# A change to a kernel

A Trainium2 kernel in raw Bass. Each change is traced through the code before it is run; then its result is given, and at the end why.

## The inputs

From the reference program:

~~~python
kernel_name = 'mk_xattn_seq_d4_seqx_r8_0d7540'
~~~

The reference program's inputs, by name, type and shape:

~~~text
x: float32 [8, 128, 128]
ctx_1024: float32 [8, 128, 128]
mask_BxS2_ff1: float32 [8, 128]
L0_xattn_wq: float32 [128, 128]
L0_xattn_wk: float32 [128, 128]
L0_xattn_wv: float32 [128, 128]
L0_xattn_wo: float32 [128, 128]
L0_xattn_bo: float32 [128]
L0_xattn_ln_gamma: float32 [128]
L0_xattn_ln_beta: float32 [128]
L1_xattn_wq: float32 [128, 1024]
L1_xattn_wk: float32 [128, 1024]
L1_xattn_wv: float32 [128, 1024]
L1_xattn_wo: float32 [1024, 128]
L1_xattn_norm_w: float32 [128]
L2_xattn_qkv_w: float32 [384, 128]
L2_xattn_sa_out_w: float32 [128, 128]
L2_xattn_sa_out_b: float32 [128]
L2_xattn_r_w1: float32 [128, 128]
L2_xattn_r_b1: float32 [128]
L2_xattn_r_w2: float32 [1, 128]
L2_xattn_r_b2: float32 [1]
L2_xattn_ca_in_w: float32 [384, 128]
L2_xattn_ca_in_b: float32 [384]
L2_xattn_ca_out_w: float32 [128, 128]
L2_xattn_ca_out_b: float32 [128]
L2_xattn_ff_w1: float32 [512, 128]
L2_xattn_ff_b1: float32 [512]
L2_xattn_ff_w2: float32 [128, 512]
L2_xattn_ff_b2: float32 [128]
L2_xattn_n1_g: float32 [128]
L2_xattn_n1_b: float32 [128]
L2_xattn_n2_g: float32 [128]
L2_xattn_n2_b: float32 [128]
L2_xattn_n3_g: float32 [128]
L2_xattn_n3_b: float32 [128]
L3_xattn_Wq: float32 [16, 128, 8]
L3_xattn_bq: float32 [16, 8]
L3_xattn_Wk: float32 [16, 128, 8]
L3_xattn_bk: float32 [16, 8]
L3_xattn_Wv: float32 [16, 128, 8]
L3_xattn_bv: float32 [16, 8]
L3_xattn_Wo: float32 [128, 128]
L3_xattn_bo: float32 [128]
L3_xattn_gamma: float32 [128]
L3_xattn_beta: float32 [128]
~~~

## The kernel

This version passes the check below. Parts that the changes do not touch are left out, as marked.

~~~python
from contextlib import ExitStack
import numpy as np
import concourse.bass as bass
from concourse import mybir
P = 128
B = 8
T = B * P
HALF = T // 2
PAIR = 2 * P
H = 16
E = 8
HD = 64
NT = H * HD // P
FF = 512
BLOCK = 64
G = 32
# ... lines 17 to 36 left out
N_MAT = _at
# ... lines 38 to 41 left out
def build(nc, xt_d, x_d, ctxt_d, mask_d, wmat_d, wcol_d, wrow_d, out_d):
    ctx = ExitStack()
    with ctx:
        def sb(name, shape, dt=F32):
            return ctx.enter_context(nc.sbuf_tensor(name, shape, dt))
        sems = {}
        def sem(name):
            if name not in sems:
                sems[name] = ctx.enter_context(nc.semaphore(name))
            return sems[name]
        wmat = sb("wmat", [P, N_MAT])
# ... lines 53 to 57 left out
        resid = sb("resid", [P, B, P])
        xn = sb("xn", [P, B, P])
        xnT = sb("xnT", [P, T])
        ctxT = sb("ctxT", [P, T])
        qT = sb("qT", [P, T])
        kT = sb("kT", [P, 2, T])
# ... lines 64 to 70 stand in the diff
        vpad = sb("vpad", [P, 2, 8, TWO])
        osum = sb("osum", [P, 2, PAIR])
        onorm = sb("onorm", [P, 2, P])
        onT = sb("onT", [P, 2, P])
        rsum = sb("rsum", [P, 2, H])
        maxs = sb("maxs", [P, 2, H])
        mres = sb("mres", [P, 2, 2, H])
# ... lines 78 to 80 left out
        stats = sb("stats", [P, B, 2])
        rstd = sb("rstd", [P, B])
# ... lines 83 to 95 left out
        identF = sb("identF", [P, P])
        identB = sb("identB", [P, P], BF16)
        causal = sb("causal", [P, 2, P], BF16)
        psum = ctx.enter_context(nc.psum_tensor("psum", [P, 8, 512], F32))
# ... lines 100 to 102 left out
        def bank(n, k=1):
            return psum[:, n, :] if k == 1 else psum[:, n:n + k, :].rearrange("p a n -> p (a n)")
        def mat(name):
            return wmat[:, MAT_AT[name][0]:MAT_AT[name][1]]
# ... lines 107 to 109 left out
        def row(name, n=1):
            i = ROWS.index(name)
            return wrow[:, i * P:(i + 1) * P].unsqueeze(1).broadcast_to([P, n, P])
        def tok(ap):
            return ap.rearrange("p (b t) -> p b t", t=P)
        def rg(j):
            return slice(G * j, G * j + G)
        def bt(b):
            return slice(b * P, b * P + P)
        class Layer:
# ... lines 120 to 129 left out
            def past(self, what, n):
                return sem(what), sum(self.PER[what][:self.at]) + n
        L0 = Layer("L0", 0, "0", E ** -0.5, vall, ctxT, ctxT)
        L2 = Layer("L2", 1, "2", P ** -0.5, vall, xnT, xnT)
# ... lines 134 to 161 left out
        FREED = {(0, 1): [(sem("kaug_out"), 1)],
                 (10, 1): [(sem("xnT_T2"), 2)], (11, 0): [L2.past("k_out", 2), L2.past("q_out", 2)],
                 (11, 1): [L2.past("v_out", 2)],
                 (13, 0): [LC.past("k_out", 1)], (13, 1): [LC.past("v_out", 1)],
                 (14, 0): [LC.past("k_out", 2)], (16, 0): [LC.past("v_out", 2)],
                 (17, 1): [L3.past("v_out", 1)], (18, 0): [L3.past("k_out", 1)],
                 (19, 1): [L3.past("v_out", 2)], (20, 0): [L3.past("k_out", 2)]}
        def freed(n, half, what, count):
            FREED.setdefault((n, half), []).append((what, count))
        for _n in range(B):
            if 2 <= _n <= 5:
# ... lines 173 to 178 stand in the diff
        freed(22, 1, sem("xnT_TF"), 1)
        freed(23, 0, sem("h_act"), 2)
        freed(23, 0, sem("h_dve"), 2)
        freed(23, 1, sem("ff_read"), 1)
        for _p in range(1, 4):
            freed(22 + 2 * _p, 0, sem("h_act"), 2 * _p + 2)
            freed(22 + 2 * _p, 0, sem("h_dve"), 2 * _p + 2)
            freed(22 + 2 * _p, 1, sem("ff_read"), _p + 1)
            if _p < 3:
                freed(23 + 2 * _p, 0, sem("xnT_T3"), _p + 1)
                freed(23 + 2 * _p, 1, *L3.past("q_out", _p + 1))
        freed(29, 0, sem("xnT_T3"), 4)
        freed(29, 1, *L3.past("q_out", 4))
        def S_ready(e, n, half):
# ... lines 193 to 195 left out
            if n == B:
                e.wait_ge(L1("exp_done"), 2 * B - 1 + half)
# ... lines 198 to 210 left out
                e.wait_ge(sem("exp_done"), 2 * n + half)
# ... lines 212 to 226 left out
        def pe_scores(e, n, half, m, mhalf):
# ... lines 228 to 257 left out
            if m is not None:
# ... lines 259 to 263 left out
                for i in range(4):
                    for a in range(2):
                        j = 2 * mhalf + a
                        mm = e.matmul(bank(4 + a)[:, bt(i)], sel[rg(j), i, :], mrow[rg(j), m % 2, :],
                                      start=False, stop=True, skip_group_check=True)
                mm.then_inc(sem("T_mm"), 1)
# ... lines 270 to 272 left out
        def pe_V(e, n):
            e.wait_ge(sem("exp_done"), 2 * n + 2)
            e.wait_ge(sem("vpad_in"), n + 1)
            if n >= 2:
                e.wait_ge(sem("z_read"), n - 1)
            if n == 0:
# ... lines 279 to 284 stand in the diff
                        pt = probs_of(n, half)[:, bt(2 * c + a)]
                        mm = e.matmul(o_bank(n)[rg(c), bt(half)], vpad[:, n % 2, 4 * half + c, G * a:G * a + G], pt,
                                      start=(a == 0), stop=(a == 1), skip_group_check=True)
            mm.then_inc(sem("V_mm"), 1)
        def pe_back(e, n):
            e.wait_ge(sem("osum"), n + 1)
            for half in range(2):
                mm = e.transpose(o_bank(n)[:, bt(2 + half)], osum[:, n % 2, bt(half)], identF[:, :])
            mm.then_inc(sem("back_mm"), 1)
        def pe_onT(e, n):
            e.wait_ge(sem("onorm"), n + 1)
            e.transpose(o_bank(n)[:, 0:P], onorm[:, n % 2, :], identF[:, :]).then_inc(sem("onT_mm"), 1)
        def pe_z(e, n):
            e.wait_ge(sem("onT"), n + 1)
            e.matmul(o_bank(n)[:, P:2 * P], onT[:, n % 2, :], mat(layer(n).o),
                     start=True, stop=True).then_inc(sem("z_mm"), 1)
        def pe_attn(e, steps, lo, hi, even, odd):
# ... lines 302 to 328 left out
             .then_inc(sem("exp_done"), 1)
        def act_osum(e, n):
            e.wait_ge(sem("V_mm"), n + 1)
            if n >= 2:
                e.wait_ge(sem("back_mm"), n - 1)
            e.copy(osum[:, n % 2, :], o_bank(n)[:, 0:PAIR]).then_inc(sem("osum"), 1)
        def act_onT(e, n):
            e.wait_ge(sem("onT_mm"), n + 1)
            if n >= 2:
                e.wait_ge(sem("z_mm"), n - 1)
            e.copy(onT[:, n % 2, :], o_bank(n)[:, 0:P]).then_inc(sem("onT"), 1)
        def act_attn(e, steps, lo, hi, even, odd):
            for s in steps:
                n1, n2, n3 = at(s - 1, lo, hi), at(s - 2, lo, hi), at(s - 3, lo, hi)
                if n3 is not None:
                    act_osum(e, n3)
                if n2 is not None:
                    act_exp(e, n2, 1)
                if n1 is not None:
                    act_mrow(e, n1)
                even(s)
                if n1 is not None:
                    act_exp(e, n1, 0)
                odd(s)
                if n3 is not None:
                    act_onT(e, n3)
# ... lines 355 to 379 left out
        def pool_attn(e, steps, lo, hi, extra):
            for s in steps:
                n, n1 = at(s, lo, hi), at(s - 1, lo, hi)
                if n1 is not None:
                    pool_v(e, n1)
                extra(s)
                if n is not None:
                    pool_split(e, n)
# ... lines 388 to 394 left out
        def dve_norm(e, n):
            o = o_bank(n)[:, PAIR:2 * PAIR].rearrange("p (h r) -> p h r", h=H)
            e.wait_ge(sem("back_mm"), n + 1)
            e.reciprocal(rsum[:, n % 2, :], o[:, :, ROW_SUM]).then_inc(sem("rsum"), 1)
            e.wait_ge(sem("rsum"), n + 1)
            if n >= 2:
                e.wait_ge(sem("onT_mm"), n - 1)
            e.tensor_tensor(onorm[:, n % 2, :].rearrange("p (h d) -> p h d", h=H), o[:, :, 0:E],
                            rsum[:, n % 2, :].unsqueeze(2).broadcast_to([P, H, E]), ALU.mult)\
             .then_inc(sem("onorm"), 1)
        def dve_z(e, n):
            L, b = layer(n), n % B
            e.wait_ge(sem("z_mm"), n + 1)
            e.wait_ge(sem(f"resid_{L.n}"), b // 4 + 1 if L in (L0, L2) else b // 2 + 1)
            e.tensor_tensor(x[:, b, :], o_bank(n)[:, P:2 * P], resid[:, b, :], ALU.add)\
             .then_inc(sem("z_read"), 1)
            dve_stats(e, L.n, b, sem("z_read"), n - b)
        def dve_stats(e, n, b, ready, past=0):
            e.wait_ge(ready, past + b + 1)
            e.bn_stats(stats6[:, b, :], x[:, b, :]).then_inc(sem(f"bn_{n}"), 1)
            e.wait_ge(sem(f"bn_{n}"), b + 1)
            e.bn_aggr(stats[:, b, :], stats6[:, b, :]).then_inc(sem(f"stats_{n}"), 1)
        def dve_attn(e, steps, lo, hi, even, odd):
            for s in steps:
                n, n3, n4 = at(s, lo, hi), at(s - 3, lo, hi), at(s - 4, lo, hi)
                if n is not None:
                    dve_max(e, n, 0)
                even(s)
                if n3 is not None:
                    dve_norm(e, n3)
                if n4 is not None:
                    dve_z(e, n4)
                if n is not None:
                    dve_max(e, n, 1)
                odd(s)
# ... lines 430 to 433 left out
        def pool_rstd(e, n, src, kind, eps, b0, nb):
            done = sem(f"rs_{n}")
            rs = rstd[:, b0:b0 + nb]
            count = 2 * (b0 // nb)
            e.wait_ge(sem(f"stats_{src}"), b0 + nb)
            if kind == "rms":
                e.wait_ge(sem(f"msq_{n}"), count + 2)
                var = meansq[:, b0:b0 + nb]
            else:
                var = stats[:, b0:b0 + nb, 1]
            e.tensor_scalar(rs, var, eps, None, ALU.add).then_inc(done, 1)
# ... lines 445 to 453 stand in the diff
        def dve_xn(e, n, kind, b0, nb):
            e.wait_ge(sem(f"rs_{n}"), 2 * (b0 // nb) + 2)
            for b in range(b0, b0 + nb):
                if kind == "rms":
                    e.tensor_scalar(xn[:, b, :], x[:, b, :], rstd[:, b:b + 1], None, ALU.mult)\
                     .then_inc(sem(f"xn_{n}"), 1)
                else:
                    e.tensor_scalar(xn[:, b, :], x[:, b, :], stats[:, b, 0:1], rstd[:, b:b + 1],
                                    ALU.subtract, ALU.mult).then_inc(sem(f"xn_{n}"), 1)
        def pe_turn(e, n, b0, nb, to, plain=False):
            if plain:
                e.wait_ge(sem("ff_read"), b0 // nb + 1)
            else:
                e.wait_ge(sem(f"xn_{n}"), b0 + nb)
            for b in range(nb):
                mm = e.transpose(bank(to)[:, bt(b)], (x if plain else xn)[:, b0 + b, :], identF[:, :])
            mm.then_inc(sem(f"turn_{n}"), 1)
        def act_turn(e, n, b0, nb, to, gain=None, bias=None):
            e.wait_ge(sem(f"turn_{n}"), b0 // nb + 1)
            e.activation(xnT[:, b0 * P:(b0 + nb) * P], bank(to)[:, 0:nb * P], ACT.Identity,
                         scale=col(gain) if gain else 1.0, bias=col(bias) if bias else 0.0)\
             .then_inc(sem(f"xnT_{n}"), 1)
        def pe_proj(e, L, name, b0, nb, to, c0=0):
            src = xnT if name == "q" else L.k_in
            for j in range(4):
                mm = e.matmul(bank(to)[rg(j), c0:c0 + nb * P], mat(L.q if name == "q" else L.k)[:, j::4],
                              src[:, b0 * P:(b0 + nb) * P], start=True, stop=True)
            mm.then_inc(sem(f"{name}_mm"), 1)
        def pe_v(e, L, g, to):
            for b in range(4):
                mm = e.matmul(bank(to)[:, bt(b)], L.v_in[:, bt(4 * g + b)], mat(L.v), start=True, stop=True)
            mm.then_inc(sem("v_mm"), 1)
        def act_proj(e, L, name, b0, nb, to, c0=0):
# ... lines 487 to 491 left out
        def act_v(e, L, g, to):
            e.wait_ge(*L.past("v_mm", g + 1))
            e.copy(L.vall[:, 4 * g:4 * g + 4, :], tok(bank(to))).then_inc(sem("v_out"), 1)
        def dve_v(e, L, g, to):
            e.wait_ge(*L.past("v_mm", g + 1))
            e.tensor_tensor(L.vall[:, 4 * g:4 * g + 4, :], tok(bank(to)), row(L.bv, 4), ALU.add)\
             .then_inc(sem("v_out"), 1)
        def dve_kept(e, name, g, src):
            out = qT if name == "q" else kT[:, L2.slot, :]
            e.tensor_tensor(
                out[:, g * HALF:(g + 1) * HALF].rearrange("p (b c t) -> p b c t", c=2, t=BLOCK),
                src.rearrange("p (b c t) -> p b c t", c=2, t=BLOCK),
                keep[:, :].unsqueeze(1).unsqueeze(3).broadcast_to([P, 4, 2, BLOCK]),
                ALU.mult).then_inc(sem(f"{name}_out"), 1)
        def send_rows(e, L, name, b0, nb, some=range(4)):
            e.wait_ge(*L.past(f"{name}_out", b0 // nb + 1))
            src = qT if name == "q" else kT[:, L.slot, :]
            to = qm if name == "q" else km[L.slot]
# ... lines 510 to 537 stand in the diff
            e.matmul(bank(to), ctxT[:, bt(c // 2)], mat("v1")[:, c % 2 * 512:(c % 2 + 1) * 512],
                     start=True, stop=True).then_inc(L1("v_mm"), 1)
# ... lines 540 to 579 stand in the diff
        def pe_out1(e, b, half):
# ... lines 581 to 642 stand in the diff
                e.wait_ge(L1("turn_mm"), 2 * b + half - 1)
            for s in range(8):
                ins = e.activation(probs[:, half, bt(s)], bank(2 * half, 2)[:, bt(s)],
                                   ACT.Exp, bias=maxs[:, b % 2, 8 * half + s:8 * half + s + 1])
            ins.then_inc(L1("exp_done"), 1)
        def act_pT1(e, b, half):
            e.wait_ge(L1("turn_mm"), 2 * b + half + 1)
            if b >= 1:
                e.wait_ge(L1("pv_mm"), 2 * b + half - 1)
# ... lines 652 to 704 stand in the diff
                e.wait_ge(sem("split_done"), B)
            e.tensor_reduce(maxs[:, b % 2, 8 * half:8 * half + 8],
                            bank(2 * half, 2).rearrange("p (h k) -> p h k", k=P), AX.X, ALU.max, negate=True)\
             .then_inc(L1("max_done"), 1)
        def dve_norm1(e, b, half):
# ... lines 710 to 713 left out
            e.wait_ge(L1("exp_done"), n)
            e.tensor_reduce(sums, p8, AX.X, ALU.add).then_inc(L1("sum"), 1)
            e.wait_ge(L1("sum"), n)
# ... lines 717 to 738 stand in the diff
                more(b, 1)
                if b + 1 < B:
                    dve_max1(e, b + 1, 1)
                more(b, 2)
        hT = mat("a1").rearrange("p (w c t) -> p w c t", w=2, c=4)
        def pe_f1(e, p):
            e.wait_ge(sem("xnT_TF"), p + 1)
            for c in range(4):
                mm = e.matmul(bank(c // 2)[:, c % 2 * PAIR:(c % 2 + 1) * PAIR], mat("f1")[:, bt(c)],
                              xnT[:, p * PAIR:(p + 1) * PAIR], start=True, stop=True)
                if c % 2:
                    mm.then_inc(sem("h_mm"), 1)
# ... lines 751 to 760 left out
        def pe_f2(e, p):
            e.wait_ge(sem("h_act"), 2 * p + 2)
            e.wait_ge(sem("h_dve"), 2 * p + 2)
            for b in range(2):
                for c in range(4):
                    mm = e.matmul(bank(2)[:, bt(b)], hT[:, p % 2, c, bt(b)], mat("f2")[:, bt(c)],
                                  start=(c == 0), stop=(c == 3))
            mm.then_inc(sem("f2_mm"), 1)
        def dve_ff(e, p):
            e.wait_ge(sem("f2_mm"), p + 1)
            e.wait_ge(sem("resid_FF"), p + 1)
            bs = slice(2 * p, 2 * p + 2)
            e.tensor_tensor(x[:, bs, :], tok(bank(2)[:, 0:PAIR]), resid[:, bs, :], ALU.add).then_inc(sem("ff_read"), 1)
        def free(e, s, odd):
            n = before(s + 1) if odd else before(s)
            e.wait_ge(sem("max_done"), 2 * n + 1 if odd else 2 * n + 2)
# ... lines 777 to 791 left out
            e.dma_start(wcol[:, :], wcol_d).then_inc(sem("in_cols"), 16)
            e.dma_start(x[:, :, :], x_d).then_inc(sem("in_x"), 16)
            e.dma_start(wrow[:, :], wrow_d.partition_broadcast(P)).then_inc(sem("in_rows"), 16)
            e.dma_start(wmat[:, c2:c3], wmat_d[:, c2:c3]).then_inc(sem("in_a1"), 16)
            e.dma_start(wmat[:, c3:N_MAT], wmat_d[:, c3:N_MAT]).then_inc(sem("in_w2"), 16)
# ... lines 797 to 821 left out
        def _(e):
# ... lines 823 to 827 left out
                            base=0, pattern=[[-1, P]], channel_multiplier=1).then_inc(sem("identF"), 1)
# ... lines 829 to 838 left out
            def extra0(s):
# ... lines 840 to 844 left out
                if s == 2:
                    e.wait_ge(sem("in_rows"), 16)
                    for g in range(2):
                        pool_resid(e, "L0", "bo_0", 4 * g, 4, "in_x", 16)
                if s in (3, 4, 5, 6):
# ... lines 850 to 868 stand in the diff
                    e.wait_ge(L1("s_mm"), 2 * B)
                    e.memset(km0[:, s - 8, :], 0.0).then_inc(sem("km0_zero"), 1)
                if 13 <= s <= 19 and s % 2:
                    pool_rstd(e, "TC", "L2", "ln", 1e-5, s - 13, 2)
# ... lines 873 to 886 left out
        def _(e):
            e.wait_ge(sem("identF"), 1)
# ... lines 889 to 905 left out
            for b in range(B):
                mm = e.transpose(kb[:, bt(b)], up[:, b, :], identB[:, :])
            mm.then_inc(sem("kaug_mm"), 1)
            e.wait_ge(sem("in_v1"), 16)
            e.wait_ge(*L0.past("v_out", 1))
            pe_v1(e, 0, v1_bank(0))
            e.wait_ge(*L0.past("k_out", 2))
            pe_v1(e, 1, v1_bank(1))
            e.wait_ge(*L0.past("q_out", 2))
            pe_v1(e, 2, v1_bank(2))
            e.wait_ge(*L0.past("v_out", 2))
# ... lines 917 to 919 left out
            def even0(s):
                if s == 1:
                    e.wait_ge(L1("v_out"), 3)
                    pe_v1(e, 6, v1_bank(6))
# ... lines 924 to 942 stand in the diff
                        e.wait_ge(L1("v_out"), c - 3)
                        pe_v1(e, c, v1_bank(c))
                if s == 1:
                    free(e, s, 1)
                    pe_v1(e, 7, v1_bank(7))
# ... lines 948 to 976 stand in the diff
                    pe_proj(e, L2, "k", 0, 4, 7)
                if (b, place) == (6, 0):
# ... lines 979 to 982 left out
                if (b, place) == (6, 1):
# ... lines 984 to 989 left out
                if (b, place) == (6, 4):
                    e.wait_ge(*L2.past("v_out", 1))
# ... lines 992 to 1025 left out
            def odd2(s):
# ... lines 1027 to 1040 left out
                if 14 <= s <= 20 and s % 2 == 0:
                    free(e, s, 1)
                    e.wait_ge(sem("xnT_TC"), (s - 14) // 2 + 1)
                    pe_proj(e, LC, "q", s - 14, 2, 0)
                if 22 <= s <= 28 and s % 2 == 0:
                    free(e, s, 1)
                    pe_f1(e, (s - 22) // 2)
                if 23 <= s <= 29 and s % 2:
# ... lines 1049 to 1055 stand in the diff
        @block.scalar
        def _(e):
            e.dma_start(mrows[:, :], mask_d.rearrange("(b t) -> b t", t=P)).then_inc(sem("in_mrows"), 16)
            e.dma_start(xnT[:, 0:HALF], xt_d[:, 0:HALF]).then_inc(sem("in_xT0"), 16)
            c0, c1, c2 = MAT_AT["v0"][0], MAT_AT["v1"][0], MAT_AT["a1"][0]
            e.dma_start(wmat[:, c0:c1], wmat_d[:, c0:c1]).then_inc(sem("in_v0"), 16)
            e.dma_start(wmat[:, c1:c2], wmat_d[:, c1:c2]).then_inc(sem("in_v1"), 16)
            e.dma_start(xnT[:, HALF:T], xt_d[:, HALF:T]).then_inc(sem("in_xT1"), 16)
# ... lines 1064 to 1067 left out
            act_proj(e, L0, "q", 4, 4, 6)
            act_v(e, L0, 1, 7)
            e.wait_ge(sem("kaug_mm"), 1)
            e.copy(kaug[:, :], bank(3).bitcast(BF16)).then_inc(sem("kaug_out"), 1)
            for c in range(4):
                act_v1(e, c, v1_bank(c))
            def even0(s):
                if s == 1:
# ... lines 1076 to 1089 stand in the diff
                    act_v1(e, 5, v1_bank(5))
                if s == 1:
# ... lines 1092 to 1111 stand in the diff
                    e.wait_ge(sem("r_mm"), 1)
                    e.activation(small[:, 6:8], bank(7)[:, 0:2], ACT.Relu, bias=col("r_b1"))\
                     .then_inc(sem("r_hidden"), 1)
                if (b, place) == (6, 2):
                    act_v(e, L2, 0, 7)
            act_l1(e, during1)
            e.wait_ge(sem("in_bias"), 64)
            def even2(s):
# ... lines 1120 to 1125 left out
                if 22 <= s <= 28 and s % 2 == 0:
                    if s > 22:
                        e.wait_ge(*L3.past("q_mm", (s - 22) // 2))
# ... lines 1129 to 1145 left out
        def _(e):
# ... lines 1147 to 1164 left out
            e.tensor_tensor(mu[:, 1, :], mu[:, 0, :], part[0][:, :, 0], ALU.subtract).then_inc(u, 1)
# ... lines 1166 to 1168 left out
            e.tensor_tensor(mu[:, 2, :], mu[:, 1, :], part[1][:, :, 0], ALU.subtract).then_inc(u, 1)
# ... lines 1170 to 1172 left out
            e.wait_ge(sem("identF"), 1)
            e.tensor_reduce(group[:, :], identF[:, :].rearrange("p (j c) -> p c j", c=G), AX.X, ALU.add)\
             .then_inc(c, 1)
            e.wait_ge(c, 1)
            e.tensor_reduce(pick[:, 0:1], group[:, 0:3], AX.X, ALU.add).then_inc(c, 1)
            e.tensor_reduce(pick[:, 4:8], group[:, 0:12].rearrange("p (k i) -> p i k", i=4), AX.X, ALU.add)\
             .then_inc(c, 1)
            e.wait_ge(c, 3)
# ... lines 1181 to 1210 stand in the diff
                    e.wait_ge(*L2.past("k_mm", 1))
                    r = sem("router")
                    e.tensor_copy(kept[:, 2, :], bank(7)).then_inc(r, 1)
                    e.wait_ge(r, 1)
                    e.tensor_reduce(small[:, 2:4], kept[:, 2, 0:P].rearrange("p (c t) -> p c t", c=2),
                                    AX.X, ALU.add).then_inc(r, 1)
                    e.wait_ge(r, 2)
                    e.tensor_scalar(small[:, 4:6], small[:, 2:4], 1.0 / BLOCK, None, ALU.mult).then_inc(r, 1)
                    e.tensor_copy(mat("v1")[:, 0:P], col("r_w2").broadcast_to([P, P])).then_inc(sem("r_hidden"), 1)
                if (b, place) == (6, 0):
                    e.wait_ge(sem("r_mm"), 2)
                    k = sem("keep")
                    e.tensor_scalar(keep[:, :], bank(7)[:, 0:2], col("r_b2"), 0.0, ALU.add, ALU.is_gt).then_inc(k, 1)
# ... lines 1224 to 1229 left out
                    e.tensor_scalar(keepr[:, 1, :], keepr[:, 0, :], -NEG, None, ALU.mult).then_inc(t, 1)
# ... lines 1231 to 1241 left out
                if (b, place) == (6, 2):
                    e.wait_ge(*L2.past("q_mm", 1))
                    dve_kept(e, "q", 0, bank(7))
                if (b, place) == (7, 1):
                    e.wait_ge(L1("exp_done"), 2 * B)
                    dve_max(e, B, 0)
                if (b, place) == (7, 2):
                    dve_max(e, B, 1)
# ... lines 1250 to 1256 stand in the diff
                    dve_v(e, L3, (s - 17) // 2, 2)
                if 23 <= s <= 29 and s % 2:
                    dve_ff(e, (s - 23) // 2)
            def output(b0):
                bs, n = slice(b0, b0 + 2), b0 // 2
                dve_xn(e, "N3", "ln", b0, 2)
                e.wait_ge(sem("xn_N3"), b0 + 2)
                e.tensor_tensor(xn[:, bs, :], xn[:, bs, :], row("g_3", 2), ALU.mult).then_inc(sem("aff3"), 1)
                e.wait_ge(sem("aff3"), n + 1)
                e.tensor_tensor(xn[:, bs, :], xn[:, bs, :], row("b_3", 2), ALU.add).then_inc(sem("out_ready"), 1)
            def odd2(s):
                if s == 9:
                    dve_xn(e, "T2", "ln", 4, 4)
                if s == 10:
                    for name, to in (("k", 0), ("q", 1)):
                        e.wait_ge(*L2.past(f"{name}_mm", 2))
# ... lines 1273 to 1347 left out
~~~

## The check

Each version is built for the chip and then run in the instruction-level simulator with its race detector on. The run must end, and the outputs must be finite and agree with the reference within bounds. A version can fail by a data race, a semaphore race, a deadlock, NaN or inf, wrong values, a read of memory that it has not written, or a refusal by the build. The simulator fills memory that was never written with NaN and refuses most reads of bytes that still belong to an earlier tile.

## Change 1, to the kernel above

~~~diff
--- before.py
+++ after.py
@@ -64,7 +64,7 @@
         qm = sb("qm", [P, 4, T])
         km0 = sb("km0", [P, 4, T])
         km1 = sb("km1", [P, 4, T])
-        u_even = sb("u_even", [P, H, PAIR])
+        qk_even = sb("qk_even", [P, 2, NT, PAIR])
         v1all = sb("v1all", [P, B, H * HD])
         probs = sb("probs", [P, 4, T])
         vall = sb("vall", [P, B, P])
@@ -173,6 +173,10 @@
                 freed(_n, 1, sem("v_out_L1"), 2 * _n + 5)
             if 2 <= _n <= 6:
                 freed(_n, 0, sem("v_out_L1"), 2 * _n + 4)
+        freed(6, 1, sem("a_out"), 1)
+        freed(7, 0, sem("a_out"), 2)
+        freed(7, 0, sem("xnT_T1"), 1)
+        freed(7, 1, sem("a_out"), 3)
         for _p in range(4):
             freed(14 + 2 * _p, 1, sem("xnT_TC"), _p + 1)
             freed(15 + 2 * _p, 0, *LC.past("q_out", _p + 1))
@@ -279,6 +283,8 @@
                 e.wait_ge(*L0.past("q_out", 2))
             if n == 1:
                 e.wait_ge(*L0.past("v_out", 2))
+            if n == B:
+                e.wait_ge(L1("z_read"), B)
             for half in range(2):
                 for a in range(2):
                     for c in range(4):
@@ -445,9 +451,9 @@
             e.wait_ge(done, count + 1)
             e.tensor_tensor(rs, rs, small[:, 0:1].broadcast_to([P, nb]), ALU.pow).then_inc(done, 1)
         def dve_msq(e, n, src, g):
-            bs = slice(4 * g, 4 * g + 4)
+            bs = slice(2 * g, 2 * g + 2)
             m = sem(f"msq_{n}")
-            e.wait_ge(sem(f"stats_{src}"), 4 * g + 4)
+            e.wait_ge(sem(f"stats_{src}"), 2 * g + 2)
             e.tensor_tensor(meansq[:, bs], stats[:, bs, 0], stats[:, bs, 0], ALU.mult).then_inc(m, 1)
             e.wait_ge(m, 2 * g + 1)
             e.tensor_tensor(meansq[:, bs], meansq[:, bs], stats[:, bs, 1], ALU.add).then_inc(m, 1)
@@ -510,28 +516,21 @@
             cols = slice(b0 * P, (b0 + nb) * P)
             for i in some:
                 e.dma_start(to[i::4, i, cols], src[i::4, cols]).then_inc(sem(f"{name}m{b0 // 4 if name == 'k' else b0 // 2}"), 16)
-        u_of = (u_even, km0[:, :, :].rearrange("p i (c k) -> p (i c) k", k=PAIR))
+        qk_of = (qk_even, km0[:, :, :].rearrange("p (a i) (c k) -> p a (i c) k", a=2, k=PAIR))
+        KIND = {"q": 0, "k": 1}
         v1 = v1all
         pT = probs[:, 2:4, :]
-        on1 = [resid[:, 2 * t:2 * t + 2, :] for t in range(4)] + \
-              [tok(wmat[:, t * 2 * P:(t + 1) * 2 * P]) for t in range(2)] + \
-              [xn[:, 4 + 2 * t:6 + 2 * t, :] for t in range(2)]
-        z1 = onorm[:, :, :].rearrange("p a q -> p (a q)")
+        on1 = (resid, kT[:, 0, :].rearrange("p (t q) -> p t q", q=P))
         a1 = mat("a1").rearrange("p (h n) -> p h n", n=P)
         kept = mat("a1").rearrange("p (w n) -> p w n", n=HALF)
         L1 = lambda what: sem(f"{what}_L1")
-        def pe_a1(e, g):
-            for t in range(4):
-                for h in range(2):
-                    r = slice(HD * h, HD * h + HD)
-                    k = 2 * (4 * g + t)
-                    mm = e.matmul(bank(2 * g + h)[:, bt(t)], a1[r, k + 1, :], a1[r, k, :],
-                                  start=True, stop=True)
+        def pe_a1(e, g, to):
+            for k in range(4):
+                mm = e.transpose(bank(to)[:, bt(k)], a1[:, 4 * g + k, :], identF[:, :])
             mm.then_inc(sem("a_mm"), 1)
-        def act_a1(e, g):
+        def act_a1(e, g, to):
             e.wait_ge(sem("a_mm"), g + 1)
-            e.copy(a1[:, 8 * g:8 * g + 8, :].rearrange("p (t h) n -> p h t n", h=2),
-                   psum[:, 2 * g:2 * g + 2, :].rearrange("p h (t n) -> p h t n", n=P)).then_inc(sem("a_out"), 1)
+            e.copy(a1[:, 4 * g:4 * g + 4, :], tok(bank(to))).then_inc(sem("a_out"), 1)
         def v1_bank(c):
             return 4 + c % 4 if c < 4 else {4: 4, 5: 5, 6: 6, 7: 0}.get(c, 0 if c % 2 else 2)
         def pe_v1(e, c, to):
@@ -540,40 +539,48 @@
         def act_v1(e, c, to):
             e.wait_ge(L1("v_mm"), c + 1)
             e.copy(v1[:, c // 2, c % 2 * 512:(c % 2 + 1) * 512], bank(to)).then_inc(L1("v_out"), 1)
-        def pe_u1(e, i, g):
-            done = i * NT + g
-            if (i, g) == (1, 4):
-                e.wait_ge(sem("xnT_T1"), 2)
+        def chunk_at(i, name, c):
+            return 8 * i + 4 * (name == "q") + c
+        def pe_chunk(e, i, name, c):
+            n = chunk_at(i, name, c)
             if i:
-                e.wait_ge(L1("u_out"), done)
-            for h in range(2):
-                mm = e.matmul(bank(7 if i else g % 4)[:, 2 * h * P:2 * (h + 1) * P], a1[:, 2 * g + h, :],
-                              ctxT[:, 2 * i * P:2 * (i + 1) * P], start=True, stop=True)
-            mm.then_inc(L1("u_mm"), 1)
-        def act_u1(e, i, g):
-            e.wait_ge(L1("u_mm"), i * NT + g + 1)
-            e.copy(u_of[i % 2][:, 2 * g:2 * g + 2, :], bank(7 if i else g % 4).rearrange("p (h k) -> p h k", h=2))\
-             .then_inc(L1("u_out"), 1)
+                e.wait_ge(L1("c_out"), n)
+            if name == "q" and c == 0:
+                e.wait_ge(sem("xnT_T1"), i + 1)
+            if i and name == "k" and c == 0 and i >= 2:
+                e.wait_ge(sem("xnT_T1"), 4)
+            src = xnT if name == "q" else ctxT
+            for t in range(2):
+                mm = e.matmul(bank(7 if i else c)[:, t * PAIR:(t + 1) * PAIR],
+                              a1[:, 2 * (2 * c + t) + KIND[name], :], src[:, i * PAIR:(i + 1) * PAIR],
+                              start=True, stop=True)
+            mm.then_inc(L1("c_mm"), 1)
+        def act_chunk(e, i, name, c):
+            e.wait_ge(L1("c_mm"), chunk_at(i, name, c) + 1)
+            e.copy(qk_of[i % 2][:, KIND[name], 2 * c:2 * c + 2, :],
+                   bank(7 if i else c).rearrange("p (t k) -> p t k", t=2)).then_inc(L1("c_out"), 1)
         def chunks(b):
             if b // 2 + 1 >= B // 2:
                 return [(), (), (), ()]
-            return [(4 * (b % 2) + n,) for n in range(4)]
+            return [(("k", "q")[b % 2], n) for n in range(4)]
         def pe_s1(e, b, half):
             i, bb = b // 2, b % 2
-            e.wait_ge(L1("u_out"), i * NT + 4 * half + 4 if b else NT)
+            e.wait_ge(L1("c_out"), chunk_at(i, "q", 2 * half + 1) + 1)
             if b >= 1:
                 e.wait_ge(L1("exp_done"), 2 * b + half - 1)
-            for g in range(2):
-                h0 = 8 * half + 4 * g
-                mm = e.matmul(bank(2 * half + g), xnT[:, bt(b)], u_of[i % 2][:, h0:h0 + 4, bt(bb)],
-                              start=True, stop=True)
+            qk = qk_of[i % 2]
+            for t in range(4):
+                for pp in range(2):
+                    r = slice(HD * pp, HD * pp + HD)
+                    mm = e.matmul(bank(2 * half + pp)[:, bt(t)], qk[r, 0, 4 * half + t, bt(bb)],
+                                  qk[r, 1, 4 * half + t, bt(bb)], start=True, stop=True)
             mm.then_inc(L1("s_mm"), 1)
         def pe_turn1(e, b, half):
             e.wait_ge(L1("norm"), 2 * b + half + 1)
             if 2 * b + half >= 1:
                 e.wait_ge(L1("pT_out"), 2 * b + half)
             else:
-                e.wait_ge(sem("exp_done"), 2 * B)
+                e.wait_ge(sem("xnT_T1"), 2)
             for s in range(8):
                 mm = e.transpose(bank(4, 2)[:, bt(s)], probs[:, half, bt(s)], identF[:, :])
             mm.then_inc(L1("turn_mm"), 1)
@@ -581,62 +588,55 @@
             e.wait_ge(L1("pT_out"), 2 * b + half + 1)
             if 2 * b + half >= 1:
                 e.wait_ge(L1("o_out"), 2 * b + half)
-            if b >= 2 and b % 2 == 0 and half == 0:
-                e.wait_ge(L1("z_read"), b // 2)
-            for s in range(8):
-                t, pp, h = s // 2, s % 2, 8 * half + s
-                mm = e.matmul(bank(6)[HD * pp:HD * pp + HD, bt(t)],
-                              v1[:, b, h * HD:(h + 1) * HD], pT[:, half, bt(s)],
-                              start=True, stop=True)
+            if half == 0:
+                if b:
+                    e.wait_ge(L1("z_read"), b)
+                else:
+                    e.wait_ge(sem("z_read"), B)
+            for t in range(4):
+                for pp in range(2):
+                    h = 8 * half + 2 * t + pp
+                    mm = e.matmul(bank(6)[HD * pp:HD * pp + HD, bt(t)],
+                                  v1[:, b, h * HD:(h + 1) * HD], pT[:, half, bt(4 * pp + t)],
+                                  start=True, stop=True)
             mm.then_inc(L1("pv_mm"), 1)
-        def z1_bank(i):
-            return bank(7 if i == B // 2 - 1 else 6)
-        def pe_z1(e, i, tiles=range(NT)):
-            e.wait_ge(L1("o_out"), 4 * (i + 1) - (tiles[-1] < NT - 1))
-            for t in tiles:
-                mm = e.matmul(z1_bank(i)[:, 0:2 * P], mat("o1")[:, bt(t)], on1[t],
+        def pe_z1(e, b):
+            e.wait_ge(L1("o_out"), 2 * b + 2)
+            for t in range(NT):
+                mm = e.matmul(bank(6)[:, 0:P], on1[b % 2][:, t, :], mat("o1")[:, bt(t)],
                               start=(t == 0), stop=(t == NT - 1))
-            if tiles[-1] == NT - 1:
-                mm.then_inc(L1("z_mm"), 1)
-        def pe_zturn1(e, i):
-            e.wait_ge(L1("z_out"), i + 1)
-            for bb in range(2):
-                mm = e.transpose(z1_bank(i)[:, bt(2 + bb)], z1[:, bt(bb)], identF[:, :])
-            mm.then_inc(L1("zt_mm"), 1)
+            mm.then_inc(L1("z_mm"), 1)
         def pe_l1(e, more):
-            pe_s1(e, 0, 0)
-            pe_s1(e, 0, 1)
             for b in range(B):
                 c = chunks(b)
+                i = b // 2 + 1
                 if b + 1 < B:
                     pe_s1(e, b + 1, 0)
-                if b >= 2 and b % 2 == 0:
-                    pe_z1(e, b // 2 - 1)
-                for g in c[0]:
-                    pe_u1(e, b // 2 + 1, g)
+                if b == 0:
+                    pe_z(e, B - 1)
+                else:
+                    pe_z1(e, b - 1)
+                if c[0]:
+                    if b == 0:
+                        e.wait_ge(sem("z_read"), B)
+                    pe_chunk(e, i, *c[0])
                 more(b, 0)
-                if b >= 2 and b % 2 == 0:
-                    pe_zturn1(e, b // 2 - 1)
                 pe_turn1(e, b, 0)
-                for g in c[1]:
-                    pe_u1(e, b // 2 + 1, g)
+                if c[1]:
+                    pe_chunk(e, i, *c[1])
                 more(b, 1)
                 pe_out1(e, b, 0)
-                for g in c[2]:
-                    pe_u1(e, b // 2 + 1, g)
+                if c[2]:
+                    pe_chunk(e, i, *c[2])
                 more(b, 2)
                 pe_turn1(e, b, 1)
-                for g in c[3]:
-                    pe_u1(e, b // 2 + 1, g)
+                if c[3]:
+                    pe_chunk(e, i, *c[3])
                 more(b, 3)
                 if b + 1 < B:
                     pe_s1(e, b + 1, 1)
-                if b == B - 1:
-                    e.wait_ge(*L2.past("q_out", 1))
-                    pe_z1(e, B // 2 - 1, range(0, NT // 2))
                 pe_out1(e, b, 1)
                 more(b, 4)
-            pe_z1(e, B // 2 - 1, range(NT // 2, NT))
         def act_exp1(e, b, half):
             e.wait_ge(L1("max_done"), 2 * b + half + 1)
             if b >= 1:
@@ -652,53 +652,33 @@
             e.copy(pT[:, half, :], bank(4, 2)).then_inc(L1("pT_out"), 1)
         def act_out1(e, b, half):
             e.wait_ge(L1("pv_mm"), 2 * b + half + 1)
-            if b >= 2 and b % 2 == 0:
-                e.wait_ge(L1("z_mm"), b // 2)
-            if b == 0 and half:
-                e.wait_ge(sem("turn_T1"), 2)
-            src = bank(6).rearrange("p (t q) -> p t q", q=P)
-            bb = b % 2
-            if half == 0:
-                to = resid[:, :, :].rearrange("p (t c) q -> p t c q", c=2)[:, :, bb, :]
-                e.copy(to, src).then_inc(L1("o_out"), 1)
-            else:
-                to = tok(wmat[:, 0:4 * P]).rearrange("p (t c) q -> p t c q", c=2)[:, :, bb, :]
-                e.copy(to, src[:, 0:2, :])
-                to = xn[:, 4:8, :].rearrange("p (t c) q -> p t c q", c=2)[:, :, bb, :]
-                e.copy(to, src[:, 2:4, :]).then_inc(L1("o_out"), 1)
-        def act_z1(e, i):
-            e.wait_ge(L1("z_mm"), i + 1)
-            if i >= 1:
-                e.wait_ge(L1("zt_mm"), i)
-            e.copy(z1, z1_bank(i)[:, 0:2 * P]).then_inc(L1("z_out"), 1)
+            if b >= 2:
+                e.wait_ge(L1("z_mm"), b - 1)
+            e.copy(on1[b % 2][:, 4 * half:4 * half + 4, :], tok(bank(6))).then_inc(L1("o_out"), 1)
         def act_l1(e, more):
-            act_exp1(e, 0, 0)
-            act_exp1(e, 0, 1)
             for b in range(B):
                 c = chunks(b)
-                if b >= 2 and b % 2 == 0:
-                    act_z1(e, b // 2 - 1)
-                for g in c[0]:
-                    act_u1(e, b // 2 + 1, g)
+                i = b // 2 + 1
+                if c[0]:
+                    act_chunk(e, i, *c[0])
                 more(b, 0)
                 act_pT1(e, b, 0)
-                for g in c[1]:
-                    act_u1(e, b // 2 + 1, g)
+                if c[1]:
+                    act_chunk(e, i, *c[1])
                 more(b, 1)
                 if b + 1 < B:
                     act_exp1(e, b + 1, 0)
-                for g in c[2]:
-                    act_u1(e, b // 2 + 1, g)
+                if c[2]:
+                    act_chunk(e, i, *c[2])
                 act_out1(e, b, 0)
                 more(b, 2)
                 act_pT1(e, b, 1)
-                for g in c[3]:
-                    act_u1(e, b // 2 + 1, g)
+                if c[3]:
+                    act_chunk(e, i, *c[3])
                 more(b, 3)
                 act_out1(e, b, 1)
                 if b + 1 < B:
                     act_exp1(e, b + 1, 1)
-            act_z1(e, B // 2 - 1)
         def dve_max1(e, b, half):
             e.wait_ge(L1("s_mm"), 2 * b + half + 1)
             if b == 0 and half == 0:
@@ -717,22 +697,18 @@
             e.reciprocal(rec, sums).then_inc(L1("rec"), 1)
             e.wait_ge(L1("rec"), n)
             e.tensor_tensor(p8, p8, rec.unsqueeze(2).broadcast_to([P, 8, P]), ALU.mult).then_inc(L1("norm"), 1)
-        def dve_z1(e, i):
-            e.wait_ge(L1("zt_mm"), i + 1)
-            xs = x[:, 2 * i:2 * i + 2, :]
-            e.tensor_tensor(xs, tok(z1_bank(i)[:, 2 * P:4 * P]), xs, ALU.add).then_inc(L1("z_read"), 1)
-            for b in (2 * i, 2 * i + 1):
-                dve_stats(e, "L1", b, L1("z_read"), i - b)
+        def dve_z1(e, b):
+            e.wait_ge(L1("z_mm"), b + 1)
+            e.tensor_tensor(x[:, b, :], bank(6)[:, 0:P], x[:, b, :], ALU.add).then_inc(L1("z_read"), 1)
+            dve_stats(e, "L1", b, L1("z_read"))
         def dve_l1(e, more):
-            dve_max1(e, 0, 0)
-            dve_max1(e, 0, 1)
             dve_norm1(e, 0, 0)
             for b in range(B):
                 if b + 1 < B:
                     dve_max1(e, b + 1, 0)
                 dve_norm1(e, b, 1)
-                if b >= 2 and b % 2 == 0:
-                    dve_z1(e, b // 2 - 1)
+                if b:
+                    dve_z1(e, b - 1)
                 more(b, 0)
                 if b + 1 < B:
                     dve_norm1(e, b + 1, 0)
@@ -850,19 +826,17 @@
                     e.memset(km1[:, s - 3, :], 0.0)
                 if s == 7:
                     e.memset(keepr[:, :, :], 0.0).then_inc(sem("km1_zero"), 1)
-                if s == 8:
-                    pool_rstd(e, "N0", "L0", "ln", 1e-5, 0, 4)
-                if s == 10:
-                    pool_rstd(e, "T1", "X1", "rms", 1e-6, 0, 4)
-            pool_attn(e, range(0, 11), 0, B, extra0)
-            pool_rstd(e, "N0", "L0", "ln", 1e-5, 4, 4)
-            pool_rstd(e, "T1", "X1", "rms", 1e-6, 4, 4)
+                if 5 <= s <= 11 and s % 2:
+                    pool_rstd(e, "N0", "L0", "ln", 1e-5, s - 5, 2)
+                if 6 <= s <= 12 and s % 2 == 0:
+                    pool_rstd(e, "T1", "X1", "rms", 1e-6, s - 6, 2)
+            pool_attn(e, range(0, 13), 0, B, extra0)
             pool_rstd(e, "T2", "L1", "ln", 1e-5, 0, 4)
             def extra2(s):
                 if s == 9:
                     pool_rstd(e, "T2", "L1", "ln", 1e-5, 4, 4)
                 if s == 10:
-                    e.wait_ge(L1("z_mm"), B // 2)
+                    e.wait_ge(L1("z_mm"), B)
                     for g in range(2):
                         pool_resid(e, "L2", "bo_2", 4 * g, 4, "stats_L1", 4 * g + 4)
                 if s in (8, 9, 10, 11):
@@ -924,19 +898,20 @@
                 if 2 <= s <= 5:
                     free(e, s, 0)
                     pe_v1(e, 2 * s + 4, v1_bank(2 * s + 4))
+                if s in (6, 7):
+                    if s == 6:
+                        e.wait_ge(sem("in_a1"), 16)
+                    free(e, s, 0)
+                    pe_a1(e, 2 * (s - 6), 2)
                 if s == 8:
                     free(e, 7, 1)
-                    e.wait_ge(L1("v_out"), 2 * B)
-                    e.wait_ge(sem("in_a1"), 16)
-                    pe_a1(e, 0)
+                    e.wait_ge(sem("a_out"), 4)
+                    pe_chunk(e, 0, "k", 0)
+                    pe_chunk(e, 0, "k", 1)
                 if s == 9:
-                    e.wait_ge(sem("a_out"), 2)
-                    pe_u1(e, 0, 0)
-                    pe_u1(e, 0, 1)
-                if s == 10:
-                    e.wait_ge(L1("u_out"), 2)
-                    pe_u1(e, 0, 4)
-                    pe_u1(e, 0, 5)
+                    e.wait_ge(L1("c_out"), 2)
+                    pe_chunk(e, 0, "q", 0)
+                    pe_chunk(e, 0, "q", 1)
             def odd0(s):
                 if s == 0:
                     for c in (4, 5):
@@ -948,29 +923,35 @@
                 if 2 <= s <= 5:
                     free(e, s, 1)
                     pe_v1(e, 2 * s + 5, v1_bank(2 * s + 5))
+                if s in (6, 7):
+                    free(e, s, 1)
+                    pe_a1(e, 2 * (s - 6) + 1, 0)
+                if s == 6:
+                    pe_turn(e, "T1", 0, 2, 1)
                 if s == 8:
                     free(e, 8, 0)
                     e.wait_ge(sem("mT_read"), B)
-                    pe_a1(e, 1)
+                    pe_chunk(e, 0, "k", 2)
+                    pe_chunk(e, 0, "k", 3)
                 if s == 9:
-                    pe_u1(e, 0, 2)
-                    pe_u1(e, 0, 3)
-                if s == 10:
-                    e.wait_ge(L1("u_out"), 4)
-                    pe_u1(e, 0, 6)
-                    pe_u1(e, 0, 7)
-            pe_attn(e, range(0, 12), 0, B, even0, odd0)
+                    e.wait_ge(L1("c_out"), 4)
+                    pe_chunk(e, 0, "q", 2)
+                    pe_chunk(e, 0, "q", 3)
+            pe_attn(e, range(0, 10), 0, B, even0, odd0)
+            e.wait_ge(sem("in_w2"), 16)
+            pe_s1(e, 0, 0)
+            pe_back(e, B - 1)
+            pe_z(e, B - 2)
             e.wait_ge(sem("exp_done"), 2 * B)
-            pe_turn(e, "T1", 0, 4, 4)
-            e.wait_ge(sem("z_read"), B)
-            e.wait_ge(sem("xnT_T1"), 1)
-            e.wait_ge(sem("in_w2"), 16)
+            pe_turn(e, "T1", 2, 2, 4)
+            pe_s1(e, 0, 1)
+            pe_onT(e, B - 1)
             def during1(b, place):
-                if (b, place) == (0, 3):
-                    e.wait_ge(L1("u_out"), NT + 4)
-                    pe_turn(e, "T1", 4, 4, 7)
+                if (b, place) in ((0, 3), (1, 3)):
+                    e.wait_ge(L1("c_out"), 12 + 4 * b)
+                    pe_turn(e, "T1", 4 + 2 * b, 2, 7)
                 if (b, place) == (5, 3):
-                    e.wait_ge(L1("u_out"), NT * B // 2)
+                    e.wait_ge(L1("c_out"), 4 * B)
                     pe_turn(e, "T2", 0, 4, 7)
                 if (b, place) == (5, 4):
                     e.wait_ge(sem("xnT_T2"), 1)
@@ -1049,7 +1030,7 @@
                     free(e, s, 1)
                     pe_turn(e, "T3", s - 23, 2, 0, plain=True)
             pe_scores(e, B + 1, 0, None, 0)
-            pe_zturn1(e, B // 2 - 1)
+            pe_z1(e, B - 1)
             pe_mT(e, B)
             pe_scores(e, B + 1, 1, B, 0)
             pe_attn(e, range(10, 37), B, N_ITEM, even2, odd2)
@@ -1076,14 +1057,14 @@
                     act_v1(e, 6, v1_bank(6))
                 if 2 <= s <= 5:
                     act_v1(e, 2 * s + 4, v1_bank(2 * s + 4))
+                if s in (6, 7):
+                    act_a1(e, 2 * (s - 6), 2)
                 if s == 8:
-                    act_a1(e, 0)
+                    act_chunk(e, 0, "k", 0)
+                    act_chunk(e, 0, "k", 1)
                 if s == 9:
-                    act_u1(e, 0, 0)
-                    act_u1(e, 0, 1)
-                if s == 10:
-                    act_u1(e, 0, 4)
-                    act_u1(e, 0, 5)
+                    act_chunk(e, 0, "q", 0)
+                    act_chunk(e, 0, "q", 1)
             def odd0(s):
                 if s == 0:
                     act_v1(e, 4, v1_bank(4))
@@ -1092,20 +1073,26 @@
                     act_v1(e, 7, v1_bank(7))
                 if 2 <= s <= 5:
                     act_v1(e, 2 * s + 5, v1_bank(2 * s + 5))
+                if s in (6, 7):
+                    act_a1(e, 2 * (s - 6) + 1, 0)
+                if s == 6:
+                    e.wait_ge(sem("in_cols"), 16)
+                    act_turn(e, "T1", 0, 2, 1, "norm_w")
                 if s == 8:
-                    act_a1(e, 1)
+                    act_chunk(e, 0, "k", 2)
+                    act_chunk(e, 0, "k", 3)
                 if s == 9:
-                    act_u1(e, 0, 2)
-                    act_u1(e, 0, 3)
-                if s == 10:
-                    act_u1(e, 0, 6)
-                    act_u1(e, 0, 7)
-            act_attn(e, range(0, 12), 0, B, even0, odd0)
-            e.wait_ge(sem("in_cols"), 16)
-            act_turn(e, "T1", 0, 4, 4, "norm_w")
+                    act_chunk(e, 0, "q", 2)
+                    act_chunk(e, 0, "q", 3)
+            act_attn(e, range(0, 10), 0, B, even0, odd0)
+            act_osum(e, B - 1)
+            act_exp1(e, 0, 0)
+            act_turn(e, "T1", 2, 2, 4, "norm_w")
+            act_onT(e, B - 1)
+            act_exp1(e, 0, 1)
             def during1(b, place):
-                if (b, place) == (0, 3):
-                    act_turn(e, "T1", 4, 4, 7, "norm_w")
+                if (b, place) in ((0, 3), (1, 3)):
+                    act_turn(e, "T1", 4 + 2 * b, 2, 7, "norm_w")
                 if (b, place) == (5, 3):
                     act_turn(e, "T2", 0, 4, 7, "n1_g", "n1_b")
                 if (b, place) == (6, 0):
@@ -1181,30 +1168,39 @@
             e.tensor_copy(ones3[:, :], pick[:, 0:1].broadcast_to([P, HALF])).then_inc(sem("sel"), 1)
             e.tensor_copy(sel[:, :, :], pick[:, 4:8].unsqueeze(2).broadcast_to([P, 4, P])).then_inc(sem("sel"), 1)
             masked_k(1, 5)
-            def norm0(g):
-                bs = slice(4 * g, 4 * g + 4)
-                dve_xn(e, "N0", "ln", 4 * g, 4)
-                e.wait_ge(sem("xn_N0"), 4 * g + 4)
-                e.tensor_tensor(xn[:, bs, :], xn[:, bs, :], row("g_0", 4), ALU.mult).then_inc(sem("aff"), 1)
-                e.wait_ge(sem("aff"), 2 * g + 1)
-                e.tensor_tensor(x[:, bs, :], xn[:, bs, :], row("b_0", 4), ALU.add).then_inc(sem("aff"), 1)
-            def input1(g):
-                for b in range(4 * g, 4 * g + 4):
-                    dve_stats(e, "X1", b, sem("aff"), 2 * g + 1 - b)
-                dve_msq(e, "T1", "X1", g)
+            def norm0(p):
+                e.wait_ge(sem("rs_N0"), 2 * p + 2)
+                for b in (2 * p, 2 * p + 1):
+                    e.scalar_tensor_tensor(out=xn[:, b, :], in0=x[:, b, :], scalar=stats[:, b, 0:1],
+                                           in1=row("g_0")[:, 0, :], op0=ALU.subtract, op1=ALU.mult)\
+                     .then_inc(sem("scaled"), 1)
+                for b in (2 * p, 2 * p + 1):
+                    e.wait_ge(sem("scaled"), b + 1)
+                    e.scalar_tensor_tensor(out=x[:, b, :], in0=xn[:, b, :], scalar=rstd[:, b:b + 1],
+                                           in1=row("b_0")[:, 0, :], op0=ALU.mult, op1=ALU.add)\
+                     .then_inc(sem("shifted"), 1)
+                for b in (2 * p, 2 * p + 1):
+                    dve_stats(e, "X1", b, sem("shifted"))
+                dve_msq(e, "T1", "X1", p)
             def even0(s):
-                if s == 9:
-                    norm0(0)
-                if s == 10:
-                    input1(0)
-                if s == 11:
-                    dve_xn(e, "T1", "rms", 0, 4)
-            dve_attn(e, range(0, 12), 0, B, even0, lambda s: None)
-            norm0(1)
+                if s in (6, 8):
+                    dve_xn(e, "T1", "rms", s - 6, 2)
+            def odd0(s):
+                if s in (5, 7, 9):
+                    norm0((s - 5) // 2)
+            dve_attn(e, range(0, 10), 0, B, even0, odd0)
+            dve_max1(e, 0, 0)
+            dve_norm(e, B - 1)
+            dve_z(e, B - 2)
+            dve_max1(e, 0, 1)
+            dve_xn(e, "T1", "rms", 4, 2)
             def during1(b, place):
                 if (b, place) == (0, 0):
-                    input1(1)
-                    dve_xn(e, "T1", "rms", 4, 4)
+                    dve_z(e, B - 1)
+                if (b, place) == (0, 1):
+                    norm0(3)
+                if (b, place) == (1, 0):
+                    dve_xn(e, "T1", "rms", 6, 2)
                 if (b, place) == (4, 2):
                     dve_xn(e, "T2", "ln", 0, 4)
                 if (b, place) == (5, 2):
@@ -1250,7 +1246,7 @@
             dve_l1(e, during1)
             def even2(s):
                 if s == 9:
-                    dve_z1(e, B // 2 - 1)
+                    dve_z1(e, B - 1)
                 if s == 13:
                     dve_v(e, LC, 0, 2)
                 if s in (17, 19):
~~~

### Trace

1. Hunks, in order.
   - `u_even` [P,H,PAIR] becomes `qk_even` [P,2,NT,PAIR].
   - New `freed` entries (6,1), (7,0), (7,1) on `a_out` and `xnT_T1`.
   - `pe_V` gains a wait at n == B.
   - `dve_msq` works on pairs.
   - `on1` becomes `resid` and `kT[:, 0]`. `pe_a1`/`act_a1` become four groups of transposes.
   - `pe_u1`/`act_u1` become `pe_chunk`/`act_chunk` with `c_mm`/`c_out`. `pe_s1` contracts over 64 rows per head.
   - `pe_out1`, `pe_z1`, `pe_l1`, `act_l1`, `dve_z1`, `dve_l1` are re-cut per block, and `zt_mm` goes.
   - Pool's norms go by pairs. Layer 0's schedule shrinks to `range(0, 10)` with a hand-written tail on PE, ACT and DVE. `norm0` uses `scalar_tensor_tensor`.

2. Space and views. `u_even` was 16·256 fp32 = 16 KiB per partition. `qk_even` is 2·8·256 fp32 = 16 KiB. The `km0` view splits i=4 into a=2, i=2 and c=4, giving 2×8×256. No growth.

3. Mathematics of the weights. The old product `a1[r, k+1]` by `a1[r, k]` then met `ctxT`, so even blocks are q and odd blocks k. `KIND = {"q": 0, "k": 1}` agrees. A transposed block as lhsT gives [head dims, tokens]. Scores for tile t and parity pp land in bank `2 * half + pp`, column block t, which is probs slot 4·pp+t. `pe_out1` reads `pT[:, half, bt(4 * pp + t)]` for head 8·half+2t+pp. The orders match, and the two row tiles write two different banks.

4. Banks of `pe_a1`. Could a score write overtake the copy back?
   - Step 6 even uses bank 2, then `freed(6, 1, sem("a_out"), 1)`.
   - Step 6 odd uses bank 0, plus bank 1 for the T1 turn, then `freed(7, 0, ...)` with `a_out` 2 and `xnT_T1` 1.
   - Step 7 even uses bank 2, then `a_out` 3. Step 7 odd uses bank 0, and step 8 waits `a_out` 4.
   Each is covered by a wait.

5. Norm pipeline, p=0. Does it wait on itself? DVE step 5 runs `dve_z(1)` and `dve_max(5,1)`, then `norm0(0)` waits `rs_N0` ≥ 2. Pool at s=5 waits `stats_L0` ≥ 2, supplied by that `dve_z(1)`. `dve_msq` then gives `msq_T1` 2, and Pool s=6 gives `rs_T1` 2 for `dve_xn` in step 6. For p=3, `dve_z(7)` stands at during1 (0,0), before `norm0(3)` at (0,1). `stats` is rewritten only after `shifted`, and `rstd` only after `shifted` and `msq`. The chain moves forward. The arithmetic (x−mean)·g, then ·rstd+b, is the affine norm.

6. Tail after `range(0, 10)`. ACT's step 9 has done `act_osum(6)`, `act_exp(7,1)` and `act_onT(6)`; the added `act_osum(7)` and `act_onT(7)` complete it. DVE adds `dve_norm(7)` and `dve_z(6)`, `dve_z(7)`. PE adds back(7), z(6), onT(7), z(7). Where `pe_attn` issues `pe_V(7)` is left out. `act_exp1(0,0)` follows `act_osum(7)`, which waits `V_mm` 8, so overwriting `probs` is ordered.

7. First chunks, i=0. Steps 8 and 9 issue k0..k3, then q0..q3, into banks 0..3. q0 waits `c_out` 2 and q2 waits 4, so each bank is drained before reuse. `pe_s1(0,0)` waits chunk_at(0,"q",1)+1 = 6, and `pe_s1(0,1)` waits 8. ACT has issued eight `act_chunk` calls by then, so both are reachable.

8. `pe_l1`, b=0.
   - `pe_s1(1,0)`: i=0, waits `c_out` 6; met.
   - `pe_z(7)`, then `z_read` ≥ 8. DVE reaches `dve_z(7)` after `dve_norm1(0,1)`, which needs only the earlier `act_exp1(0,1)`.
   - `chunks(0)` is k0..k3 of i=1. Their numbers are 8..11, so `c_out` ends at 12.
   - more(0,3) waits `c_out` 12, turns T1 pair 2 through bank 7; then `pe_s1(1,1)` waits 8, and `pe_out1(0,1)`.
   All reachable.

9. `pe_l1`, b=1. The first instruction group is `pe_s1(e, b + 1, 0)`, that is block 2, half 0, with i = 2//2 = 1. Its wait is `e.wait_ge(L1("c_out"), chunk_at(i, "q", 2 * half + 1) + 1)` = 8+4+1+1 = 14. Has anything raised `c_out` past 12? Chunks 12 and 13 are ("q",0) and ("q",1) of i=1. `chunks(1)` returns the four q entries, and PE issues them in b=1 at c[0]..c[3], all after `pe_s1(2,0)`.

10. Could another queue supply the two counts? Only `act_chunk` increments `c_out`. Its next call, `act_chunk(1,"q",0)`, first waits `c_mm` ≥ 13, which only `pe_chunk(1,"q",0)` can give, and that stands behind the blocked wait in PE's own program. The hooks of `during1` at b=0 hold a turn, not a chunk. In the old code the same place waited `u_out` 8+4 = 12, because half 0 needed only u chunks 0..3, all issued during b=0. Splitting by k then q moved the need to 14 but kept `pe_s1` first. PE therefore stays blocked, ACT blocks on `c_mm` 13, and DVE blocks in `dve_max1(2,0)` on `s_mm` 5.

11. Remaining places. `pe_chunk(1,"q",0)` reuses bank 7 after the T1 turn of b=0 with only `xnT_T1` ≥ 2 and `c_out` ≥ 12, while that turn's copy brings `xnT_T1` to 3. This would be a possible race on bank 7, but the instruction lies behind the blocked wait. `pe_z1` reads `on1[b % 2]`, guarded by `o_out` 2b+2, and `act_out1` waits `z_mm` b−1 before reuse. Bank 6 is guarded by `L1("z_read")`.

12. Weighing. The bank 7 hazard depends on timing and is never reached. The circular wait at b=1 is certain on every schedule: PE needs `c_out` 14 with a maximum of 12 while the two missing chunks follow it in PE's own stream. The forecast is a deadlock.

Verdict before the run: it deadlocks (chance of passing: 3 in 100).

### Result

The version deadlocked.

~~~text
DeadlockException: Deadlock detected!
simulate(): machine quiescent with 21 timeline(s) still parked — deadlock:
  core 0 I-1578: parked on SemWait { wait: SyncWait { sync_type: semaphore, id: 196, ant_name: Some("c_out_L1"), wait_mode: sem_ge_imm, wait_value: Some(14), wait_reg: None }, receive_overhead_ns: 12 }
  core 0 I-368: parked on SemWait { wait: SyncWait { sync_type: semaphore, id: 155, ant_name: Some("stats_L1"), wait_mode: sem_ge_imm, wait_value: Some(4), wait_reg: None }, receive_overhead_ns: 35 }
  core 0 I-4236: parked on SemWait { wait: SyncWait { sync_type: semaphore, id: 195, ant_name: Some("c_mm_L1"), wait_mode: sem_ge_imm, wait_value: Some(13), wait_reg: None }, receive_overhead_ns: 8 }
  core 0 I-5193: parked on SemWait { wait: SyncWait { sync_type: semaphore, id: 156, ant_name: Some("s_mm_L1"), wait_mode: sem_ge_imm, wait_value: Some(5), wait_reg: None }, receive_overhead_ns: 7 }
[cut]
~~~

## Trying a fix

Steps 9 and 10 found it: c_out_L1 14 is PE's pe_s1(2,0), c_mm_L1 13 is ACT, s_mm_L1 5 is DVE. Score half 0 must follow q chunks 0 and 1 at odd b. Step 11's bank 7 reuse also needs xnT_T1 3.

~~~diff
--- before.py
+++ after.py
@@ -547,5 +547,5 @@
                 e.wait_ge(L1("c_out"), n)
             if name == "q" and c == 0:
-                e.wait_ge(sem("xnT_T1"), i + 1)
+                e.wait_ge(sem("xnT_T1"), 3 if i == 1 else i + 1)
             if i and name == "k" and c == 0 and i >= 2:
                 e.wait_ge(sem("xnT_T1"), 4)
@@ -611,5 +611,5 @@
                 c = chunks(b)
                 i = b // 2 + 1
-                if b + 1 < B:
+                if b + 1 < B and b % 2 == 0:
                     pe_s1(e, b + 1, 0)
                 if b == 0:
@@ -625,4 +625,6 @@
                 if c[1]:
                     pe_chunk(e, i, *c[1])
+                if b + 1 < B and b % 2:
+                    pe_s1(e, b + 1, 0)
                 more(b, 1)
                 pe_out1(e, b, 0)
~~~

At b=1 chunks 12 and 13 bring c_out to 14 before pe_s1(2,0), which still precedes pe_out1(1,0) and its wait on DVE. Even b keeps its order, since z_read 8 needs the earlier score. The turn at (0,3) supplies xnT_T1 3 before chunk q0. No space is added. The risk is a second fault in left-out lines or in the new tail, hidden so far by the deadlock. Chance of passing: 77 in 100.

The patched version passed the check.

The run confirms that the order cures the deadlock and that the new tail passes; it was not run on a chip. For b = 1, 3 and 5 it gives up issuing the next block's half 0 score ahead of `pe_z1(b - 1)`, the first two q chunks and `pe_turn1(b, 0)`. "Step 11's bank 7 reuse also needs xnT_T1 3" is too strong: `pe_z1(0)` already waits `o_out` 2, posted after the turn's copy in ACT's queue. No run tested that hunk alone.

## Why change 1 failed

The deciding rule comes from the code: a wait cannot be met by increments that need work queued behind it on the same engine. Before the change, half 0 of block 2 needed only the u chunks of heads 0 to 7, and b = 0 issued all four of them, so looking ahead at the top of b = 1 was safe. A chip would hang too (not run); the Trainium skill's hang guide lists unsatisfiable semaphore waits as a cause.

The trace in hindsight. The forecast was right, and steps 9 and 10 decided it.

Step 11 is false in "with only `xnT_T1` ≥ 2 and `c_out` ≥ 12". Before that chunk PE also passes `pe_z1(0)`, which waits `o_out` 2. `act_out1(0, 1)` posts that, and ACT, a strict FIFO, issues it after the turn's copy. So the bank 7 race was likely closed already; no run shows it. Step 12 repeats that hazard. The patched version states the order outright, with a wait for `xnT_T1` 3 before chunk (1, "q", 0).

Step 6 leaves the place of `pe_V(7)` to left-out lines.

To carry over. When a per-item product is split into two operands produced in separate batches, recompute the count that each consumer waits for and check that its producers are issued before it on the same queue, at the first trip where the double-buffer index changes.
